# A change to a kernel

A Trainium2 kernel in raw Bass. Each change is traced through the code before it is run; then its result is given, and at the end why.

## The inputs

The reference program's inputs, by name, type and shape:

~~~text
x: float32 [4, 256, 128]
ctx_1024: float32 [4, 1601, 128]
fside_BxSxS2_0: float32 [4, 256, 1601]
mask_Bx1x1xS2_ff0: float32 [4, 1, 1, 1601]
L0_attn_Wqkv: float32 [384, 128]
L0_attn_Wo: float32 [128, 128]
L0_xattn_Wq: float32 [4, 128, 16, 64]
L0_xattn_Wk: float32 [4, 128, 16, 64]
L0_xattn_Wv: float32 [4, 128, 16, 64]
L0_xattn_Wo: float32 [4, 16, 64, 128]
L0_xattn_Wth: float32 [4, 1, 32]
L0_xattn_bth: float32 [4, 32]
L0_xattn_Wto: float32 [4, 32, 1]
L0_xattn_bto: float32 [4, 1]
L0_xattn_Wf1: float32 [4, 128, 512]
L0_xattn_bf1: float32 [4, 512]
L0_xattn_Wf2: float32 [4, 512, 128]
L0_xattn_bf2: float32 [4, 128]
L0_ffn_Wg: float32 [8, 128]
L0_ffn_W1: float32 [8, 256, 128]
L0_ffn_W2: float32 [8, 128, 256]
L0_ffn_W3: float32 [8, 256, 128]
~~~

## The kernel

This version passes the check below. Parts that the changes do not touch are left out, as marked.

~~~python
from contextlib import ExitStack
import concourse.bass as bass
from concourse import mybir
F32 = mybir.dt.float32
F32R = mybir.dt.float32r
ALU = mybir.AluOpType
ACT = mybir.ActivationFunctionType
P = 128
B, S, D, T = 4, 256, 128, 1601
FT = S // P
L, HEADS, HD, HID = 4, 16, 64, 32
STEPS = L * B
PAIRS = HEADS // 2
UNITS = HEADS * FT
TT = -(-T // P)
LAST = T - (TT - 1) * P
TE = T + T % 2
TG = 4
CUT = 1024
FILT, FB = 512, 4
SH, SHD, GH = 16, 8, 4
SG = SH // GH
E, EH, CAP = 8, 256, 128
TOK = B * S
# ... lines 25 to 36 stand in the diff
AT_FINAL = PER_PAIR * (PAIRS - 1 - AHEAD)
AT_FIRST = AT_FINAL + len(flat(FINAL))
AT_SECOND = AT_FIRST + PER_PAIR
TASKS = AT_SECOND + len(flat(SECOND))
# ... lines 41 to 43 left out
NORMS = 2
CHAIN_SA = 3 + 4
CHAIN_STEP = 2 * 4 + 1
def task_number(s, local):
    return OPENED + s * TASKS + local
def opening(emit):
    first = len(START)
# ... lines 51 to 53 left out
def turn_of(s, emit, each_j):
# ... lines 55 to 57 left out
    with each_j(0, (PAIRS - 1 - AHEAD) // 2) as j:
        for half in range(2):
            one(s, 2 * j + AHEAD + half, half, MIDDLE, 2 * PER_PAIR * j + PER_PAIR * half, PER_PAIR * half,
                2 * PER_PAIR * j + PER_PAIR * (half - 1) + qk)
    one(s, PAIRS - 2, 0, MIDDLE, AT_FINAL - PER_PAIR, AT_FINAL - PER_PAIR, AT_FINAL - 2 * PER_PAIR + qk)
    one(s, PAIRS - 1, 1, FINAL, AT_FINAL, AT_FINAL, AT_FINAL - PER_PAIR + qk)
    one(s + 1, 0, 0, MIDDLE, AT_FIRST, AT_FIRST, AT_FINAL + flat(FINAL).index("QK"))
    one(s + 1, 1, 1, SECOND, AT_SECOND, AT_SECOND, AT_FIRST + qk)
# ... lines 66 to 72 stand in the diff
    step, pair = (s, p) if p < PAIRS else (s + 1, p - PAIRS)
    return (step // B * PAIRS + pair) % (L * PAIRS)
def build(nc, d):
    with ExitStack() as ctx:
        def sb(name, shape):
            return ctx.enter_context(nc.sbuf_tensor(name, shape, F32))
        def sem(name):
            return ctx.enter_context(nc.semaphore(name))
        psum = ctx.enter_context(nc.psum_tensor("banks", [P, 8, 512], F32))
        ident = sb("ident", [P, P])
        half = sb("half", [P, 8])
# ... lines 84 to 86 left out
        xs = sb("xs", [P, B, FT, D])
        x_sa = sb("x_sa", [P, B, FT, D])
        dist = sb("dist", [P, 2, FT, T])
        maskb = sb("maskb", [P, T])
        relu = sb("relu", [P, 2, FT, T])
        nb_next = sb("nb_next", [P, FT, T])
        nb_cur = sb("nb_cur", [P, FT, T])
        ctxT = sb("ctxT", [P, 2, 2, TE])
# ... lines 95 to 103 stand in the diff
        bf2 = sb("bf2", [P, D])
        xcur = sb("xcur", [P, FT, D])
        xmid = sb("xmid", [P, FT, D])
        xn = sb("xn", [P, FT, D])
        xnT = sb("xnT", [P, 2, S])
        q_sb = sb("q_sb", [P, 2, S])
# ... lines 110 to 119 stand in the diff
        vv = sb("vv", [P, TILES])
        sd = sb("sd", [P, TILES])
        rs = sb("rs", [P, TILES])
        def sems(*names):
            return [sem(n) for n in names]
# ... lines 125 to 140 stand in the diff
            "sa_pTc", "sa_pv", "sa_on", "sa_oT", "sa_oTc", "sa_y")
        sa_added = sem("sa_added")
        (mo_x, mo_xT, mo_xTc, mo_sc, mo_scc, mo_max, mo_e, mo_w, mo_wT, mo_h, mo_sil, mo_g, mo_y,
         mo_acc, out_ready) = sems(
# ... lines 145 to 148 left out
        sin = flatD1[:, 4 * D:8 * D].rearrange("p (a b) -> p a b", a=FT)
        wqkvT = flatD1[:, 8 * D:11 * D]
        woT = flatD1[:, 11 * D:12 * D]
        cmask = flatD1[:, 12 * D:15 * D]
# ... lines 153 to 159 stand in the diff
        qkT = flatT[:, 1536:2048].rearrange("p (a b) -> p a b", a=2)
        o_sa = flatT[:, 2048:2304].rearrange("p (a b) -> p a b", a=2)
        oT_sa = flatT[:, 2304:2560]
        v_sa = flatT[:, 2560:3072].rearrange("p (i a b) -> p i a b", i=2, a=FT)
# ... lines 164 to 181 left out
        flatP = prob[:, :, :].rearrange("p a b -> p (a b)")
        rooms = ((flatR, 2, 6), (flatP, 0, 3), (flatT, 0, 3), (flatV, 0, 3), (flatC, 0, 3))
        gat = [room[:, i * TOK:(i + 1) * TOK] for room, lo, hi in rooms for i in range(lo, hi)]
        sc8 = flatN[0:E, 0:TOK]
# ... lines 186 to 192 stand in the diff
        wT = sb("wT", [P, TILES, E])
        x_tiles = d["x"].rearrange("b (t p) d -> p b t d", p=P)
        f_tiles = d["fside"].rearrange("b (t p) k -> b p t k", p=P)
        def tiles_of(g):
            return range(4 * g, min(4 * g + 4, TT))
        def rows_of(t):
            return P if t < TT - 1 else LAST
        block = ctx.enter_context(nc.Block())
        def apart(eng):
            eng.sem_inc(carried, 1)
# ... lines 203 to 211 stand in the diff
            for dst, name in ((ident[:], "ident"), (wqkvT, "wqkvT"), (woT, "woT"), (hmask[:], "hmask"),
                              (cmask, "cmask"), (cos, "cos"), (sin, "sin")):
                sp.dma_start(dst, d[name]).then_inc(const_ld, 16)
            for dst, name in ((coef[:, 0], "wth"), (coef[:, 1], "bth"), (negc[:], "wto"), (nbto[:], "bto")):
                sp.dma_start(dst, d[name].to_broadcast(dst.shape)).then_inc(coef_ld, 16)
            sp.dma_start(xs[:], x_tiles).then_inc(x_ld, 16)
            sp.dma_start(maskb[:], d["mask"][0].to_broadcast([P, T])).then_inc(mask_ld, 16)
            sp.dma_start(dist[:, 0], f_tiles[0]).then_inc(dist_ld, 16)
            sp.wait_ge(nmask_done, 1)
            sp.dma_start(maskb[:], d["mask"][1].to_broadcast([P, T])).then_inc(mask_ld, 16)
            for b in range(B):
                if b >= 1:
                    sp.wait_ge(sa_qkv, FT * b)
                sp.dma_start(sa_xT, d["xT"][b]).then_inc(xT_ld, 16)
            sp.wait_ge(x_written, B)
            sp.wait_ge(dist_ld, 16)
# ... lines 228 to 270 stand in the diff
                        sp.dma_start(dist[:, s % 2], f_tiles[(s + 2) % B]).then_inc(dist_ld, 16)
                    elif at == AT_FIRST:
# ... lines 273 to 278 stand in the diff
            sp.wait_ge(mo_x, 1)
            sp.dma_start(wgT, d["wgT"]).then_inc(gate_ld, 16)
            for e in range(2):
                sp.dma_start(w13[:, e], d["wexp"][e, :, 0:2 * EH]).then_inc(exp_ld[e], 16)
            sp.dma_start(w2, d["wexp"][:, :, 2 * EH:3 * EH].rearrange("e p c -> p e c")).then_inc(w2_ld, 16)
            for e in range(2, E):
                sp.wait_ge(mo_h, 4 * (e - 1))
                sp.dma_start(w13[:, e % 2], d["wexp"][e, :, 0:2 * EH]).then_inc(exp_ld[e % 2], 16)
            sp.wait_ge(out_ready, 1)
# ... lines 288 to 297 stand in the diff
            nc.gpsimd.memset(ctxT[:, :, :, T:TE], 0.0)
            nc.gpsimd.memset(half[:], 0.5).then_inc(half_set, 1)
            pool.wait_ge(half_set, 1)
# ... lines 301 to 304 left out
            def split_ctxT(s, parity):
                high, low = ctxT[:, parity, 0, 0:T], ctxT[:, parity, 1, 0:T]
                pool.wait_ge(ctxT_ld, 16 * (s + 1))
                nc.gpsimd.tensor_copy(high.bitcast(F32R), ctxT_in[:]).then_inc(ctxT_high, 1)
                pool.wait_ge(ctxT_high, s + 1)
                nc.gpsimd.tensor_tensor(low.bitcast(F32R), ctxT_in[:], high, ALU.subtract).then_inc(ctxT_split, 1)
# ... lines 311 to 314 left out
            with pool.Fori(0, STEPS) as s:
                pool.wait_ge(scores, 2 * UNITS * s + 2)
# ... lines 317 to 322 left out
        def _(pe):
            mat = nc.tensor.matmul
            def turn(out, in_, k=P):
                return nc.tensor.transpose(out, in_, ident[0:k, 0:k])
            pe.wait_ge(const_ld, 16 * 7)
            def sa_project(b):
                pe.wait_ge(xT_ld, 16 * (b + 1))
                if b is not FIRST_BATCH:
                    pe.wait_ge(sa_scored, 2 * GH * SG * b)
# ... lines 332 to 340 left out
            def sa_head_scores(b, g):
                for h in range(GH):
                    pe.wait_ge(sa_qm, GH * (b * SG + g) + h + 1)
# ... lines 344 to 346 left out
            def sa_outputs(b, g):
                group = b * SG + g
                for h in range(GH):
                    pe.wait_ge(sa_exp, GH * group + h + 1)
                    if h >= 2:
                        pe.wait_ge(sa_pTc, GH * group + h - 1)
# ... lines 353 to 355 left out
                pe.wait_ge(sa_pTc, GH * group + GH)
# ... lines 357 to 367 left out
            def sa_batch(b, more):
# ... lines 369 to 377 left out
                pe.wait_ge(sa_on, (b + 1) * SG)
# ... lines 379 to 386 left out
            sa_project(FIRST_BATCH)
            sa_turn(FIRST_BATCH)
            sa_head_scores(FIRST_BATCH, 0)
# ... lines 390 to 396 stand in the diff
                    pe.wait_ge(xn_done, 1 if isinstance(s, int) else
                               NORMS * (s + 1) if kind == "XN1" else NORMS * s + 1)
                    for ft in range(FT):
                        last = turn(ps[:, ft * P:(ft + 1) * P], xn[:, ft, :])
                elif kind in ("Q", "Q0"):
                    pe.wait_ge(w_ld[parity], 16 * (s * (PAIRS // 2) + p // 2 + 1))
                    last = mat(ps[:, 0:S], wpair[:, parity, 0, :], xnT[:, 0], start=True, stop=True)
# ... lines 404 to 421 stand in the diff
                    for i in range(2):
                        f = 2 * int(kind[1]) + i
                        last = mat(ps[:, i * S:(i + 1) * S], wf1[:, f * P:(f + 1) * P], xnT[:, 1],
                                   start=True, stop=True)
                else:
                    ft = int(kind[1]) - 2
                    for f in range(FB):
                        last = mat(ps[:, 0:P], hT[:, f, ft * P:(ft + 1) * P], wf2[:, f, :],
                                   start=(f == 0), stop=(f == FB - 1))
                last.then_inc(mm, 1)
            def unit_scores(s, u, k, parity, qk_task, of_step):
                n = s * UNITS + u
                if qk_task is not None:
                    pe.wait_ge(mm_copied, qk_task + 3)
                for c, (lo, hi) in enumerate(((0, CUT), (CUT, TE))):
                    pe.wait_ge(scored, 2 * n + c + 1)
                    for i, a in enumerate(range(lo, hi, 512)):
# ... lines 439 to 495 stand in the diff
            pe.wait_ge(mo_xTc, 1)
            pe.wait_ge(gate_ld, 16)
            for c in range(2):
                last = mat(psum[0:E, 2 + c, :], wgT, x2T[:, c * 512:(c + 1) * 512], start=True, stop=True)
# ... lines 500 to 512 left out
            pe.wait_ge(mo_g, 4 * E)
# ... lines 514 to 530 left out
        def _(act):
            fun = nc.scalar.activation
            def bias_relu(n, buf, slot):
                act.wait_ge(term_done, n + 1)
                fun(relu[:, buf], slot, ACT.Relu, bias=coef[:, 1, bass.ds(n, 1)],
                    scale=coef[:, 0, bass.ds(n, 1)]).then_inc(relu_done, 1)
            act.wait_ge(coef_ld, 16 * 4)
            act.wait_ge(dist_ld, 16)
            def sa_exps(b, g):
                for h in range(GH):
                    for a in range(2):
                        act.wait_ge(sa_scored, 2 * GH * (b * SG + g) + 2 * h + a + 1)
                        part = s_sa[:, g % 2, h, 0:P] if a == 0 else s_sa[:, g % 2, h, P:3 * P]
                        last = fun(part, part, ACT.Exp, scale=-1.0, bias=nm_sa[:, g % 2, a, h:h + 1],
                                   accum_out=rs_sa[:, g % 2, a, h:h + 1])
                    last.then_inc(sa_exp, 1)
            def sa_batch(b, more):
                for g in range(SG):
# ... lines 549 to 551 left out
                    for h in range(GH):
                        act.wait_ge(sa_pT, GH * group + h + 1)
                        fun(pT_sa[:, h, :], psum[:, 4 + h % 2, 0:3 * P], ACT.Copy).then_inc(sa_pTc, 1)
# ... lines 555 to 562 left out
                bias_relu(i, i, dist[:, 0])
            sa_exps(FIRST_BATCH, 0)
# ... lines 565 to 586 stand in the diff
                for k in range(4):
                    u = 4 * p + k
# ... lines 589 to 598 stand in the diff
            act.wait_ge(mo_max, 1)
            fun(ex8, sc8, ACT.Exp, bias=sm8[:, 0:1]).then_inc(mo_e, 1)
            for i in range(4 * E):
# ... lines 602 to 604 left out
                fun(sil[:, i % 2, :], psum[:, HBANKS[i % 4], :], ACT.Silu).then_inc(mo_sil, 1)
        @block.vector
        def _(dve):
            v = nc.vector
            chain = {"base": 0, "n": 0}
            def link(ins):
                chain["n"] += 1
                ins.then_inc(dve_chain, 1)
                dve.wait_ge(dve_chain, chain["base"] + chain["n"])
            def norm_stats(src, width, before):
# ... lines 615 to 621 left out
                v.tensor_scalar(vv[:, 0:width], mv[:, 0:width, 1], before, None, ALU.add).then_inc(var_ready, 1)
# ... lines 623 to 632 left out
            def bias_term(n, buf, first, tiles=range(FT), out=nb_next):
                if 0 in tiles:
                    dve.wait_ge(relu_done, n + 1)
                    dve.wait_ge(term_done, n + 2)
# ... lines 637 to 641 left out
                if FT - 1 in tiles:
                    last.then_inc(term_done, 1)
# ... lines 644 to 647 left out
            dve.wait_ge(mask_ld, 16)
# ... lines 649 to 653 left out
            def sa_rotate(b):
                dve.wait_ge(sa_qkv, FT * (b + 1))
                for ft in range(FT):
                    ps = psum[:, ft, 0:2 * D]
# ... lines 658 to 663 left out
                v.tensor_tensor(qkr, rot1, rot2, ALU.add).then_inc(sa_rope, 1)
            def sa_mask_queries(g):
                for h in range(GH):
                    v.tensor_scalar(qm[:, g % 2, h, :], qkT[:, 0, :], hmask[:, g * GH + h:g * GH + h + 1], None,
                                    ALU.mult).then_inc(sa_qm, 1)
            def sa_mask_scores(b, g):
                for h in range(GH):
                    dve.wait_ge(sa_scores, GH * (b * SG + g) + h + 1)
# ... lines 672 to 683 left out
            def sa_batch(b, more):
                chain["base"], chain["n"] = after_front + b * CHAIN_SA, 0
                for g in range(SG):
# ... lines 687 to 697 left out
                    v.reciprocal(ri_sa[:], rs_sa[:, g % 2]).then_inc(sa_ri, 1)
                    dve.wait_ge(sa_ri, group + 1)
                    lo, hi = g * GH * SHD, (g + 1) * GH * SHD
                    v.tensor_tensor(o_sa[:, :, lo:hi].rearrange("p a (h c) -> p a h c", c=SHD),
                                    psum[:, 7, 0:2 * GH * SHD].rearrange("p (a h c) -> p a h c", a=2, c=SHD),
                                    ri_sa[:].rearrange("p a (h o) -> p a h o", o=1).to_broadcast([P, 2, GH, SHD]),
                                    ALU.mult).then_inc(sa_on, 1)
# ... lines 705 to 707 left out
                v.tensor_copy(oT_sa, psum[:, 6, 0:S]).then_inc(sa_oTc, 1)
# ... lines 709 to 712 left out
                v.memset(tick[:], 0.0).then_inc(sa_added, 1)
# ... lines 714 to 723 left out
            def copy(kind, s, n, bank, p, parity):
                ps = psum[:, bank, :]
                dve.wait_ge(mm, n + 1)
                if kind[0] == "X":
                    last = v.tensor_copy(xnT[:, int(kind == "XN2")], ps[:, 0:S])
                elif kind in ("Q", "Q0"):
                    for h in range(2):
                        k = slice(h * HD, (h + 1) * HD)
                        last = v.tensor_scalar(q_sb[k, h, :], ps[k, 0:S], -float(HD) ** -0.5, None, ALU.mult)
                elif kind in ("QK", "QK0"):
                    high, low = (qk_sb[:, parity, i].rearrange("p h c -> p (h c)") for i in range(2))
# ... lines 735 to 747 stand in the diff
                elif kind[0] == "H":
                    for i in range(2):
                        f = 2 * int(kind[1]) + i
                        last = v.tensor_scalar(hT[:, f, :], ps[:, i * S:(i + 1) * S], bf1[:, f:f + 1], 0.0,
                                               ALU.add, ALU.max)
# ... lines 753 to 782 stand in the diff
                v.tensor_scalar(maskb[:], maskb[:], -1.0, nbto[:, bass.ds(s, 1)], ALU.mult, ALU.add
                                ).then_inc(nmask_done, 1)
                dve.wait_ge(nmask_done, s + 1)
            def pair(s, p, parity, kind, base, odd, qk_task):
                off = 0
                leads = isinstance(p, int) and p == 0
                if leads:
# ... lines 790 to 796 stand in the diff
                    if normed == 1:
                        dve.wait_ge(x_written, s + 2)
                        source = xs[:, (s + 1) % B]
                    elif normed == 2:
                        dve.wait_ge(mm_copied, base + 2)
# ... lines 802 to 808 left out
                    if normed == 2:
                        dve.wait_ge(ffn_ld, 16 * 4 * s)
                        link(v.tensor_tensor(xmid[:], xcur[:],
# ... lines 812 to 823 stand in the diff
            v.tensor_copy(x_sa[:], xs[:]).then_inc(x_kept, 1)
            norm(B, lambda t: xs[:, 0, t, :], FT, 0.0, 1e-6, lambda t: xn[:, t, :], xn_done)
            dve.wait_ge(term_done, HID + 2)
            v.tensor_copy(nb_cur[:], nb_next[:]).then_inc(nb_copied, 1)
# ... lines 828 to 838 left out
            first = B + 1 + NORMS * STEPS
            dve.wait_ge(x_written, B + STEPS)
            dve.wait_ge(dist_ld, 16 * (STEPS + 2))
            dve.wait_ge(relu_done, HID * (STEPS + 1) + 4 * AHEAD)
            dve.wait_ge(x_kept, 1)
            dve.wait_ge(exped, STEPS * UNITS + 4 * AHEAD)
# ... lines 845 to 852 left out
            v.tensor_copy(x2T, psum[:, 0:2, :].rearrange("p a b -> p (a b)")).then_inc(mo_xTc, 1)
# ... lines 854 to 856 left out
            def gate(i):
                dve.wait_ge(mo_sil, i + 1)
                v.tensor_tensor(gat[i // 2][:, i % 2 * 512:(i % 2 + 1) * 512], sil[:, i % 2, :],
                                psum[:, HBANKS[i % 4] + 1, :], ALU.mult).then_inc(mo_g, 1)
            assert 2 * (CAP // 8) == 4 * E
            for r in range(CAP // 8):
                link(v.max(top8[:], work))
                if r == 0:
                    v.tensor_scalar(sm8[:, 0:1], top8[:, 0:1], -1.0, None, ALU.mult).then_inc(mo_max, 1)
                    v.memset(tick[:], 0.0).then_inc(mo_scc, 1)
                gate(2 * r)
                link(v.match_replace(out=work, in_to_replace=top8[:], in_values=work, imm_value=-BIG))
# ... lines 869 to 874 stand in the diff
            v.tensor_scalar(w8, w8, sm8[:, 2:3], None, ALU.mult).then_inc(mo_w, 1)
            dve.wait_ge(mo_wT, 1)
            link(v.tensor_copy(wT[:], psum[:, 6, 0:TILES * E].rearrange("p (t e) -> p t e", e=E)))
            for e in range(E):
# ... lines 879 to 888 left out
            dve.wait_ge(mo_acc, 2 * E)
            norm(first + 2, lambda t: acc[:, t, :], TILES, 1e-5, 0.0, lambda t: yout[:, t, :], out_ready)
def kernel(**inputs):
# ... lines 892 to 894 left out
    def f(name):
        return np.ascontiguousarray(inputs[name])
    x, ctx = f("x"), f("ctx_1024")
# ... lines 898 to 907 stand in the diff
    pos = np.arange(S, dtype=np.float32)
    freq = np.exp(-np.float32(np.log(10000.0)) * np.arange(0, SHD, 2, dtype=np.float32) / np.float32(SHD))
    angle = np.repeat(pos[:, None] * freq[None, :].astype(np.float32), 2, axis=1)
    sign = np.tile(np.array([-1.0, 1.0], np.float32), SHD // 2)
    wide = lambda a: np.tile(a.astype(np.float32), (1, 2 * SH)).reshape(FT, P, 2 * D).transpose(1, 0, 2)
    upper = np.where(np.arange(P)[None, :] > np.arange(P)[:, None], 1e30, 0.0).astype(np.float32)
    cmask = np.concatenate([upper, np.zeros((P, P), np.float32), upper], axis=1)
# ... lines 915 to 923 stand in the diff
        "bto": f("L0_xattn_bto").reshape(L)[steps].reshape(1, -1),
        "wf1": f("L0_xattn_Wf1"), "wf2": f("L0_xattn_Wf2").reshape(L, FB, P, D).transpose(0, 2, 1, 3),
        "bf1": f("L0_xattn_bf1").reshape(L, FB, P).transpose(0, 2, 1), "bf2": f("L0_xattn_bf2").reshape(L, 1, D),
        "wgT": f("L0_ffn_Wg").T,
# ... lines 928 to 937 left out
~~~

## The check

Each version is built for the chip and then run in the instruction-level simulator with its race detector on. The run must end, and the outputs must be finite and agree with the reference within bounds. A version can fail by a data race, a semaphore race, a deadlock, NaN or inf, wrong values, a read of memory that it has not written, or a refusal by the build. The simulator fills memory that was never written with NaN and refuses most reads of bytes that still belong to an earlier tile.

## Change 1, to the kernel above

~~~diff
--- before.py
+++ after.py
@@ -25,12 +25,18 @@
 TILES = TOK // P
 BIG = 3.0e38
 START = ["XN1", "Q0", "QK0"]
-OPENING = [(None, "VO", "Q"), (None, "QK0"), ("PV",), ("PV",)]
-MIDDLE = [("PV", "VO", "Q"), ("PV", "QK"), ("PV", "OT"), ("PV", "Y")]
-FINAL = [("PV", "VO"), ("PV", "XN1"), ("PV", "Q", "OT"), ("PV", "QK", "Y")]
-SECOND = [("PV", "VO", "Q", "XN2"), ("PV", "QK", "H0"), ("PV", "OT", "H1"), ("PV", "Y", "Y2", "Y3")]
+OPENING = [("Q",), ("QK0",), (), ("PVa",)]
+MIDDLE = [("Q",), ("PVb", "QK"), ("OA", "OB"), ("PVa",)]
+FINAL = [(), ("PVb", "XN1"), ("OA", "OB", "Q"), ("QK", "PVa")]
+SECOND = [("Q", "XN2"), ("PVb", "QK", "H0"), ("OA", "OB", "H1"), ("PVa", "Y2", "Y3")]
 def flat(kind):
-    return [name for slot in kind for name in slot if name]
+    return [name for slot in kind for name in slot]
+GROUPS = 20
+SLOT_AT = (0, 6, 10, 16)
+TURN_AT = ((0, 1, 4, 5), (0, 1, 2, 3), (0, 1, 2, 3), (0, 1, 2, 3))
+VALUE_AT = {0: {2: 2, 3: 3}, 2: {0: 4, 1: 5}}
+def group_number(s, p, k, j):
+    return (s * PAIRS + p) * GROUPS + (SLOT_AT[k] + j - 2)
 AHEAD = 2
 PER_PAIR = len(flat(MIDDLE))
 OPENED = len(START) + len(flat(OPENING)) + PER_PAIR
@@ -66,7 +72,7 @@
 def pair_of(name, p, parity):
     if name in ("Q", "QK", "QK0"):
         return p + 1, 1 - parity
-    if name in ("OT", "Y"):
+    if name in ("OA", "OB", "PVb"):
         return p - 1, 1 - parity
     return p, parity
 def weights_row(s, p):
@@ -95,9 +101,9 @@
         ctxT_in = sb("ctxT_in", [P, T])
         prob = sb("prob", [P, 2, T])
         probT = sb("probT", [P, 2, TT, P])
-        ctxN = sb("ctxN", [P, 2, TT, P])
-        wpair = sb("wpair", [P, 2, 5, P])
-        vo = sb("vo", [P, 2, 2, P])
+        value = sb("value", [P, 2, TT, P])
+        wpair = sb("wpair", [P, 2, 3, P])
+        wo = sb("wo", [P, 2, P])
         wf1 = sb("wf1", [P, FILT])
         wf2 = sb("wf2", [P, FB, D])
         bf1 = sb("bf1", [P, FB])
@@ -110,10 +116,9 @@
         qk_sb = sb("qk_sb", [P, 2, 2, 2, S])
         nmA = sb("nmA", [P, 4])
         nm = sb("nm", [P, 4])
-        rsum = sb("rsum", [P, 4])
+        rsum = sb("rsum", [P, 2, 4])
         rinv = sb("rinv", [P, 4])
-        On = sb("On", [P, 2, 4, P])
-        OT = sb("OT", [P, 4, P])
+        outT = sb("outT", [P, FT, P])
         hT = sb("hT", [P, FB, S])
         bn = sb("bn", [P, TILES, 6])
         mv = sb("mv", [P, TILES, 2])
@@ -125,16 +130,17 @@
         (const_ld, coef_ld, x_ld, xT_ld, out_st) = sems("const_ld", "coef_ld", "x_ld", "xT_ld", "out_st")
         (dist_ld, gate_ld, sa_ri, mo_n, carried) = sems("dist_ld", "gate_ld", "sa_ri", "mo_n", "carried")
         w_ld = sems("w_ld0", "w_ld1")
-        (mask_ld, ctxT_ld, ctxN_ld, ffn_ld) = sems("mask_ld", "ctxT_ld", "ctxN_ld", "ffn_ld")
+        wo_ld = sems("wo_ld0", "wo_ld1")
+        (mask_ld, ctxT_ld, ffn_ld) = sems("mask_ld", "ctxT_ld", "ffn_ld")
         (ctxT_high, ctxT_split, qk_high, x_kept) = sems("ctxT_high", "ctxT_split", "qk_high", "x_kept")
         exp_ld = sems("expert_ld0", "expert_ld1")
         w2_ld = sem("w2_ld")
         (half_set, nmask_done, nb_copied, dve_chain, var_ready, std_ready, x_written,
          xn_done) = sems("half_set", "nmask_done", "nb_copied", "dve_chain", "var_ready",
                          "std_ready", "x_written", "xn_done")
-        (scores, scored, exped, turned, turn_copied, on_done, rinv_done, mm, mm_copied,
+        (scores, scored, exped, turned, turn_copied, rinv_done, mm, mm_copied,
          relu_done, term_done) = sems("scores", "scored", "exped", "turned", "turn_copied",
-                                      "on_done", "rinv_done", "mm", "mm_copied", "relu_done", "term_done")
+                                      "rinv_done", "mm", "mm_copied", "relu_done", "term_done")
         (sa_qkv, sa_rope, sa_turned, sa_qm, sa_scores, sa_scored, sa_exp, sa_pT, sa_pTc,
          sa_pv, sa_on, sa_oT, sa_oTc, sa_y) = sems(
             "sa_qkv", "sa_rope", "sa_turned", "sa_qm", "sa_scores", "sa_scored", "sa_exp", "sa_pT",
@@ -153,7 +159,7 @@
         sa_xT = flatD1[:, 15 * D:17 * D]
         hmask = sb("hmask", [P, SH])
         flatT = probT[:, :, :, :].rearrange("p a b c -> p (a b c)")
-        flatV = ctxN[:, :, :, :].rearrange("p i a b -> p (i a b)")
+        flatV = value[:, :, :, :].rearrange("p i a b -> p (i a b)")
         qkr = flatT[:, 0:512].rearrange("p (a b) -> p a b", a=2)
         rot1 = flatT[:, 512:1024].rearrange("p (a b) -> p a b", a=2)
         rot2 = flatT[:, 1024:1536].rearrange("p (a b) -> p a b", a=2)
@@ -186,7 +192,7 @@
         work = flatN[0:E, TOK:2 * TOK]
         ex8 = flatN[0:E, 2 * TOK:3 * TOK]
         keep = hT[0:E, :, :].rearrange("p a b -> p (a b)")
-        w8 = On[0:E, :, :, :].rearrange("p a b c -> p (a b c)")
+        w8 = ctxT_in[0:E, 0:TOK]
         top8 = sb("top8", [E, 8])
         sm8 = sb("sm8", [E, 4])
         tick = sb("tick", [P, 1])
@@ -203,9 +209,7 @@
         @block.sync
         def _(sp):
             sp.sem_inc(scored, 2)
-            sp.sem_inc(turned, 2 * TG)
             sp.sem_inc(turn_copied, 2)
-            sp.sem_inc(on_done, 4)
             sp.sem_inc(mm_copied, 2)
             sp.sem_inc(term_done, 2)
             sp.sem_inc(sa_added, 1)
@@ -228,43 +232,38 @@
             sp.dma_start(dist[:, 1], f_tiles[1]).then_inc(dist_ld, 16)
             for p in range(2):
                 sp.dma_start(wpair[:, p], d["wpair"][p]).then_inc(w_ld[p], 16)
+                sp.dma_start(wo[:, p], d["wo"][p]).then_inc(wo_ld[p], 16)
             def load_ctxT(s):
                 sp.dma_start(ctxT_in[:], d["ctxT"][s % B]).then_inc(ctxT_ld, 16)
-            def load_ctxN(s, parity):
-                rows = d["ctx"][s % B]
-                whole = (TT - 1) * P
-                sp.dma_start(ctxN[:, parity, 0:TT - 1], rows[0:whole].rearrange("(t p) d -> p t d", p=P)
-                             ).then_inc(ctxN_ld, 16)
-                sp.dma_start(ctxN[0:LAST, parity, TT - 1], rows[whole:T]).then_inc(ctxN_ld, 16)
             def load_ffn(s):
                 layer = s // B % L
                 for dst, name in ((wf1, "wf1"), (wf2, "wf2"), (bf1, "bf1")):
                     sp.dma_start(dst[:], d[name][layer]).then_inc(ffn_ld, 16)
                 sp.dma_start(bf2[:], d["bf2"][layer].to_broadcast([P, D])).then_inc(ffn_ld, 16)
-            def load_weights(s, p, number, half):
+            def load_weights(s, p, half):
+                sp.wait_ge(turned, 4 if isinstance(s, int) and s == 0 and p == 0 else group_number(s, p, 0, 3) + 1)
+                apart(sp)
+                sp.dma_start(wpair[:, half], d["wpair"][weights_row(s, p + 2)]).then_inc(w_ld[half], 16)
+            def load_wo(s, p, number, half):
                 sp.wait_ge(mm, number + 1)
                 apart(sp)
-                sp.dma_start(wpair[:, half], d["wpair"][weights_row(s, p)]).then_inc(w_ld[half], 16)
+                sp.dma_start(wo[:, 1 - half], d["wo"][weights_row(s, p + 1)]).then_inc(wo_ld[1 - half], 16)
             load_ctxT(0)
-            load_ctxN(0, 0)
             load_ffn(0)
             sp.wait_ge(term_done, HID + 3)
             sp.dma_start(maskb[:], d["mask"][2 % B].to_broadcast([P, T])).then_inc(mask_ld, 16)
-            load_weights(0, 2, len(START) + flat(OPENING).index("VO"), 0)
-            load_weights(0, 3, OPENED - PER_PAIR + flat(MIDDLE).index("VO"), 1)
+            load_weights(0, 0, 0)
+            load_weights(0, 1, 1)
+            load_wo(0, 1, OPENED - PER_PAIR + flat(MIDDLE).index("OB"), 1)
             with sp.Fori(0, STEPS) as s:
                 starts = [PER_PAIR * i for i in range(PAIRS - AHEAD)] + [AT_FIRST, AT_SECOND]
                 for i, at in enumerate(starts):
                     name = FINAL if at == AT_FINAL else SECOND if at == AT_SECOND else MIDDLE
-                    load_weights(s, AHEAD + i + 2, task_number(s, at + flat(name).index("VO")), i % 2)
-                    if i == 0:
+                    load_weights(s, AHEAD + i, i % 2)
+                    if at == AT_FINAL:
                         sp.wait_ge(ctxT_split, s + 1)
                         apart(sp)
                         load_ctxT(s + 1)
-                    elif i == 1:
-                        sp.wait_ge(mm, task_number(s, 0))
-                        apart(sp)
-                        load_ctxN(s + 1, (s + 1) % 2)
                     elif i == 2:
                         sp.wait_ge(relu_done, HID * (s + 1))
                         apart(sp)
@@ -273,6 +272,7 @@
                         sp.wait_ge(term_done, HID * (s + 2) + 3)
                         apart(sp)
                         sp.dma_start(maskb[:], d["mask"][(s + 3) % B].to_broadcast([P, T])).then_inc(mask_ld, 16)
+                    load_wo(s, AHEAD + i, task_number(s, at + flat(name).index("OB")), i % 2)
                 sp.wait_ge(x_written, B + s + 1)
                 apart(sp)
                 load_ffn(s + 1)
@@ -288,10 +288,11 @@
             sp.dma_start(d["out"].rearrange("b (t p) d -> p (b t) d", p=P), yout).then_inc(out_st, 16)
             sp.wait_ge(out_st, 16)
             sp.wait_ge(ctxT_ld, 16 * (STEPS + 1))
-            sp.wait_ge(ctxN_ld, 16 * 2 * (STEPS + 1))
             sp.wait_ge(ffn_ld, 16 * 4 * (STEPS + 1))
             for ld in w_ld:
                 sp.wait_ge(ld, 16 * (STEPS * PAIRS // 2 + 2))
+            sp.wait_ge(wo_ld[0], 16 * (STEPS * PAIRS // 2 + 2))
+            sp.wait_ge(wo_ld[1], 16 * (STEPS * PAIRS // 2 + 1))
             sp.wait_ge(mask_ld, 16 * (STEPS + 3))
         @block.gpsimd
         def _(pool):
@@ -390,7 +391,7 @@
             with pe.Fori(0, B - 1) as b:
                 sa_batch(b, True)
             sa_batch(B - 1, False)
-            def task(kind, s, n, bank, p, parity):
+            def task(kind, s, n, bank, p, parity, of_task=None):
                 ps = psum[:, bank, :]
                 pe.wait_ge(mm_copied, n + (2 if kind in ("Q0", "QK0") else 1))
                 if kind[0] == "X":
@@ -404,18 +405,15 @@
                 elif kind in ("QK", "QK0"):
                     last = mat(ps, wpair[:, parity, 1, :], q_sb[:, :, :].rearrange("p h c -> p (h c)"),
                                start=True, stop=True)
-                elif kind == "VO":
-                    last = mat(ps[:, 0:2 * P], wpair[:, parity, 2, :],
-                               wpair[:, parity, 3:5, :].rearrange("p h c -> p (h c)"), start=True, stop=True)
-                elif kind == "OT":
-                    pe.wait_ge(on_done, 4 + s * UNITS + 4 * (p + 1))
-                    for k in range(4):
-                        last = turn(ps[:, k * P:(k + 1) * P], On[:, parity, k, :])
-                elif kind == "Y":
+                elif kind in ("OA", "OB"):
+                    h = int(kind == "OB")
+                    k = slice(h * HD, (h + 1) * HD)
+                    if h == 0:
+                        pe.wait_ge(wo_ld[parity], 16 * (s * (PAIRS // 2) + p // 2 + 1))
+                        pe.wait_ge(mm_copied, of_task + 3)
                     for ft in range(FT):
-                        for h in range(2):
-                            last = mat(ps[:, ft * P:(ft + 1) * P], OT[:, 2 * h + ft, :], vo[:, parity, h, :],
-                                       start=(h == 0), stop=(h == 1))
+                        last = mat(ps[:, ft * P:(ft + 1) * P], outT[k, ft, :], wo[k, parity, :],
+                                   start=True, stop=True)
                 elif kind[0] == "H":
                     if kind == "H0":
                         pe.wait_ge(ffn_ld, 16 * 4 * s)
@@ -439,57 +437,96 @@
                         z = min(a + 512, hi)
                         for part, (qp, cp) in enumerate(((1, 0), (0, 1), (0, 0))):
                             last = mat(psum[:, 2 * c + i, 0:z - a],
-                                       qk_sb[:, parity, qp, k // 2, (k % 2) * P:(k % 2 + 1) * P].bitcast(F32R),
+                                       qk_sb[:, parity, qp, k % 2, (k // 2) * P:(k // 2 + 1) * P].bitcast(F32R),
                                        ctxT[:, of_step, cp, a:z].bitcast(F32R),
                                        start=(part == 0), stop=(part == 2))
                     last.then_inc(scores, 1)
-            def unit_turn(s, u, k, groups):
-                n = s * UNITS + u
+            def unit_turn(s, p, k, groups):
+                buf = (k - 1) % 2
                 for g in groups:
                     if g == 0:
-                        pe.wait_ge(exped, n + 1)
-                    pe.wait_ge(turn_copied, TG * n + g + 1)
+                        pe.wait_ge(exped, s * UNITS + 4 * p + k)
+                    number = group_number(s, p, k, TURN_AT[k][g])
+                    pe.wait_ge(turn_copied, number + 1)
                     for i, t in enumerate(tiles_of(g)):
                         m = rows_of(t)
-                        last = turn(psum[0:m, 4 + g % 2, i * P:(i + 1) * P], prob[:, k % 2, t * P:t * P + m])
+                        last = turn(psum[0:m, 4 + g % 2, i * P:(i + 1) * P], prob[:, buf, t * P:t * P + m])
                     last.then_inc(turned, 1)
-            def unit_pv(s, u, k, number, bank, of_step):
-                n = s * UNITS + u
-                pe.wait_ge(turn_copied, TG * (n + 1) + 2)
-                pe.wait_ge(mm_copied, number + 1)
-                for t in range(TT):
+            def value_tiles(s, number, parity, g):
+                pe.wait_ge(turn_copied, number + 1)
+                for i, t in enumerate(tiles_of(g)):
                     m = rows_of(t)
-                    last = mat(psum[:, bank, 0:P], probT[0:m, k % 2, t, :], ctxN[0:m, of_step, t, :],
-                               start=(t == 0), stop=(t == TT - 1))
-                last.then_inc(mm, 1)
+                    last = mat(psum[0:m, 4 + g % 2, i * P:(i + 1) * P], ctxT_in[:, t * P:t * P + m],
+                               wpair[:, parity, 2, :], start=True, stop=True)
+                last.then_inc(turned, 1)
+            def both_pv(number, bank, parity, tiles):
+                for t in tiles:
+                    m = rows_of(t)
+                    for h in range(2):
+                        last = mat(psum[h * HD:(h + 1) * HD, bank, 0:P], value[0:m, parity, t, h * HD:(h + 1) * HD],
+                                   probT[0:m, h, t, :], start=(t == 0), stop=(t == TT - 1))
+                if TT - 1 in tiles:
+                    last.then_inc(mm, 1)
             def pair(s, p, parity, kind, base, odd, qk_task):
                 off = 0
                 leads = isinstance(p, int) and p == 0
+                pv_task = None
                 for k in range(4):
                     u = 4 * p + k
                     if leads and k == 0:
                         pe.wait_ge(ctxT_split, s + 1)
                     unit_scores(s, u, k, parity, qk_task if k == 0 else None, s % 2)
-                    if kind is not OPENING or k >= 1:
-                        unit_turn(s, u - 1, (k - 1) % 4, (0, 1))
-                    if kind[k][0]:
-                        if leads and k == 2:
-                            pe.wait_ge(ctxN_ld, 32 * (s + 1))
-                        unit_pv(s, u - 2, (k - 2) % 4, base + off, 6 + (odd + off) % 2,
-                                (s + 1) % 2 if leads and k < 2 else s % 2)
+                    names = list(kind[k])
+                    if names and names[0] == "QK" and k == 3:
+                        task("QK", s, base + off, 6 + (odd + off) % 2, *pair_of("QK", p, parity))
                         off += 1
-                    if kind is not OPENING or k >= 1:
-                        unit_turn(s, u - 1, (k - 1) % 4, (2, 3))
-                    for name in kind[k][1:]:
-                        task(name, s, base + off, 6 + (odd + off) % 2, *pair_of(name, p, parity))
+                        names = names[1:]
+                    turns = kind is not OPENING or k >= 1
+                    if names and names[0] in ("PVa", "PVb"):
+                        pv_task = base + off
+                        bank, at = 6 + (odd + off) % 2, pair_of(names[0], p, parity)[1]
+                        pe.wait_ge(mm_copied, pv_task + 1)
+                        slot = k - 1
+                        pe.wait_ge(turn_copied, group_number(s, p, slot, TURN_AT[slot][3]) + 3)
+                        both_pv(pv_task, bank, at, range(0, 8))
+                        unit_turn(s, p, k, (0, 1))
+                        both_pv(pv_task, bank, at, range(8, TT))
+                        unit_turn(s, p, k, (2, 3))
                         off += 1
+                        names = names[1:]
+                    elif turns:
+                        unit_turn(s, p, k, (0, 1))
+                    if k == 0:
+                        for g in (2, 3):
+                            value_tiles(s, g if kind is OPENING else group_number(s, p, 0, VALUE_AT[0][g]), parity, g)
+                        if turns:
+                            unit_turn(s, p, k, (2, 3))
+                    for name in names:
+                        task(name, s, base + off, 6 + (odd + off) % 2, *pair_of(name, p, parity), of_task=pv_task)
+                        off += 1
+                        if name == "OB":
+                            unit_turn(s, p, k, (2, 3))
+                    if k == 2:
+                        if "OB" not in kind[k]:
+                            unit_turn(s, p, k, (2, 3))
+                        if kind is FINAL:
+                            pe.wait_ge(ctxT_ld, 16 * (s + 2))
+                        for g in (0, 1):
+                            value_tiles(s, group_number(s, p, 2, VALUE_AT[2][g]), 1 - parity, g)
+                    elif k == 1 and "PVb" not in kind[k]:
+                        unit_turn(s, p, k, (2, 3))
+            pe.wait_ge(ctxT_ld, 16)
+            pe.wait_ge(w_ld[0], 16)
+            pe.wait_ge(sa_pTc, GH * B * SG)
+            for g in (0, 1):
+                value_tiles(0, g, 0, g)
             for i, name in enumerate(START):
                 task(name, -1, i, 6 + i % 2, PAIRS, 0)
             opening(pair)
             with pe.Fori(0, STEPS) as s:
                 turn_of(s, pair, pe.Fori)
             pe.wait_ge(mo_x, 1)
-            pe.wait_ge(turn_copied, TG * (STEPS * UNITS + 4 * AHEAD - 1) + 2)
+            pe.wait_ge(turn_copied, group_number(STEPS, 1, 3, 3) + 3)
             for t in range(TILES):
                 last = turn(psum[:, t // 4, t % 4 * P:(t % 4 + 1) * P], x2[:, t, :])
             last.then_inc(mo_xT, 1)
@@ -565,22 +602,27 @@
             with act.Fori(0, B - 1) as b:
                 sa_batch(b, True)
             sa_batch(B - 1, False)
-            def unit_exp(s, u, k):
+            def unit_exp(s, u, k, parity):
                 n = s * UNITS + u
                 act.wait_ge(scored, 2 * n + 4)
                 fun(prob[:, k % 2, :], prob[:, k % 2, :], ACT.Exp, scale=-1.0, bias=nm[:, k:k + 1],
-                    accum_out=rsum[:, k:k + 1]).then_inc(exped, 1)
-            def unit_copy(s, u, k, groups):
-                n = s * UNITS + u
+                    accum_out=rsum[:, parity, k:k + 1]).then_inc(exped, 1)
+            def unit_copy(s, p, k, groups):
+                buf = (k - 1) % 2
                 for g in groups:
-                    act.wait_ge(turned, TG * (n + 2) + g + 1)
-                    if g == 0:
-                        act.wait_ge(on_done, n + 3)
+                    act.wait_ge(turned, group_number(s, p, k, TURN_AT[k][g]) + 1)
                     ts = tiles_of(g)
                     m = rows_of(ts[-1])
-                    fun(probT[0:m, k % 2, ts[0]:ts[-1] + 1, :],
+                    fun(probT[0:m, buf, ts[0]:ts[-1] + 1, :],
                         psum[0:m, 4 + g % 2, 0:len(ts) * P].rearrange("p (t q) -> p t q", q=P), ACT.Copy
                         ).then_inc(turn_copied, 1)
+            def value_copy(number, parity, g):
+                act.wait_ge(turned, number + 1)
+                ts = tiles_of(g)
+                m = rows_of(ts[-1])
+                fun(value[0:m, parity, ts[0]:ts[-1] + 1, :],
+                    psum[0:m, 4 + g % 2, 0:len(ts) * P].rearrange("p (t q) -> p t q", q=P), ACT.Copy
+                    ).then_inc(turn_copied, 1)
             def pair(s, p, parity, kind, base, odd, qk_task):
                 if isinstance(p, int) and p == 0:
                     act.wait_ge(dist_ld, 16 * (s + 2))
@@ -589,10 +631,18 @@
                     turned_before = kind is not OPENING or k >= 1
                     bias_relu((s + 1) * HID + u, k % 2, dist[:, (s + 1) % 2])
                     if turned_before:
-                        unit_copy(s, u - 1, (k - 1) % 4, (0, 1))
-                    unit_exp(s, u, k)
+                        unit_copy(s, p, k, (0, 1))
+                    if k == 0:
+                        for g in (2, 3):
+                            value_copy(g if kind is OPENING else group_number(s, p, 0, VALUE_AT[0][g]), parity, g)
+                    unit_exp(s, u, k, parity)
                     if turned_before:
-                        unit_copy(s, u - 1, (k - 1) % 4, (2, 3))
+                        unit_copy(s, p, k, (2, 3))
+                    if k == 2:
+                        for g in (0, 1):
+                            value_copy(group_number(s, p, 2, VALUE_AT[2][g]), 1 - parity, g)
+            for g in (0, 1):
+                value_copy(g, 0, g)
             opening(pair)
             with act.Fori(0, STEPS) as s:
                 turn_of(s, pair, act.Fori)
@@ -735,13 +785,21 @@
                     v.tensor_copy(high.bitcast(F32R), ps).then_inc(qk_high, 1)
                     dve.wait_ge(qk_high, s * PAIRS + p + 1)
                     last = v.tensor_tensor(low.bitcast(F32R), ps, high, ALU.subtract)
-                elif kind == "VO":
-                    last = v.tensor_copy(vo[:, parity], ps[:, 0:2 * P].rearrange("p (h c) -> p h c", h=2))
-                elif kind == "OT":
-                    last = v.tensor_copy(OT[:], ps.rearrange("p (k c) -> p k c", k=4))
-                elif kind == "Y":
-                    before = xs[:, s % B] if isinstance(p, int) and p == 0 else xcur[:]
-                    last = v.tensor_tensor(xcur[:], before, ps[:, 0:S].rearrange("p (a c) -> p a c", a=2), ALU.add)
+                elif kind in ("PVa", "PVb"):
+                    last = v.tensor_copy(outT[:, int(kind == "PVb"), :], ps[:, 0:P])
+                elif kind in ("OA", "OB"):
+                    h = int(kind == "OB")
+                    if h:
+                        dve.wait_ge(mm_copied, n + 2)
+                        apart(dve)
+                    dve.wait_ge(rinv_done, s * PAIRS + p + 1)
+                    apart(dve)
+                    for ft in range(FT):
+                        first = isinstance(p, int) and p == 0 and h == 0
+                        before = xs[:, s % B, ft] if first else xcur[:, ft]
+                        last = v.scalar_tensor_tensor(out=xcur[:, ft], in0=ps[:, ft * P:(ft + 1) * P],
+                                                      scalar=rinv[:, 2 * ft + h:2 * ft + h + 1], in1=before,
+                                                      op0=ALU.mult, op1=ALU.add)
                 elif kind in ("Y2", "Y3"):
                     ft = int(kind[1]) - 2
                     last = v.tensor_tensor(xs[:, (s + B - 1) % B, ft], xmid[:, ft], ps[:, 0:P], ALU.add)
@@ -753,30 +811,24 @@
                 last.then_inc(mm_copied, 1)
                 if kind == "Y3":
                     v.memset(tick[:], 0.0).then_inc(x_written, 1)
-            def unit_add(s, u, k, ends):
-                n = s * UNITS + u
-                dve.wait_ge(turned, TG * (n + 1))
+            def unit_add(s, p, k, opens):
+                n = s * UNITS + 4 * p + k
+                if not opens:
+                    slot, of = ((k - 1), p) if k else (3, p - 1)
+                    dve.wait_ge(turned, group_number(s, of, slot, TURN_AT[slot][3]) + 1)
                 for c, (lo, hi) in enumerate(((0, CUT), (CUT, T))):
                     dve.wait_ge(scores, 2 * n + c + 1)
                     if c == 1:
-                        if ends:
-                            o = (k - 2) % 4
-                            dve.wait_ge(exped, n - 1)
-                            v.reciprocal(rinv[:, o:o + 1], rsum[:, o:o + 1]).then_inc(rinv_done, 1)
                         dve.wait_ge(scored, 2 * n + 3)
                     apart(dve)
                     v.tensor_tensor_reduce(
                         out=prob[:, k % 2, lo:hi],
                         in0=psum[:, 2 * c:2 * c + 2, :].rearrange("p a b -> p (a b)")[:, 0:hi - lo],
-                        in1=nb_cur[:, k % 2, lo:hi], scale=1.0, scalar=BIG if c == 0 else nmA[:, k:k + 1],
+                        in1=nb_cur[:, k // 2, lo:hi], scale=1.0, scalar=BIG if c == 0 else nmA[:, k:k + 1],
                         op0=ALU.add, op1=ALU.min, accum_out=(nmA if c == 0 else nm)[:, k:k + 1]).then_inc(scored, 1)
-            def unit_norm(s, u, k, number, bank, parity):
-                n = s * UNITS + u
-                dve.wait_ge(mm, number + 1)
-                dve.wait_ge(rinv_done, n + 1)
-                v.tensor_scalar(On[:, parity, k, :], psum[:, bank, 0:P], rinv[:, k:k + 1], None, ALU.mult
-                                ).then_inc(mm_copied, 1)
-                v.memset(tick[:], 0.0).then_inc(on_done, 1)
+            def invert_sums(s, p, parity):
+                dve.wait_ge(exped, s * UNITS + 4 * p)
+                v.reciprocal(rinv[:], rsum[:, 1 - parity, :]).then_inc(rinv_done, 1)
             def negate_mask(s):
                 dve.wait_ge(term_done, HID * s + 2)
                 dve.wait_ge(mask_ld, 16 * (s + 1))
@@ -790,7 +842,9 @@
                     negate_mask(s + 1)
                 for k in range(4):
                     u = 4 * p + k
-                    unit_add(s, u, k, kind[k][0] == "PV")
+                    unit_add(s, p, k, kind is OPENING and k == 0)
+                    if k == 1 and kind is not OPENING:
+                        invert_sums(s, p, parity)
                     term = ((s + 1) * HID + u, k % 2, leads and k == 0)
                     out = nb_cur if kind is FINAL and k == 3 else nb_next
                     normed = k == 0 and {id(FINAL): 1, id(SECOND): 2}.get(id(kind), 0)
@@ -812,12 +866,8 @@
                                              bf2[:].rearrange("p (o c) -> p o c", o=1).to_broadcast([P, FT, D]),
                                              ALU.add))
                     for name in kind[k]:
-                        if name == "PV":
-                            unit_norm(s, u - 2, (k - 2) % 4, base + off, 6 + (odd + off) % 2,
-                                      parity if k >= 2 else 1 - parity)
-                        elif name:
-                            copy(name, s, base + off, 6 + (odd + off) % 2, *pair_of(name, p, parity))
-                        off += 1 if name else 0
+                        copy(name, s, base + off, 6 + (odd + off) % 2, *pair_of(name, p, parity))
+                        off += 1
                     bias_term(*term, [1], out)
             chain["base"], chain["n"] = after_sa, 0
             dve.wait_ge(x_written, B)
@@ -869,6 +919,8 @@
                 gate(2 * r + 1)
             link(v.tensor_tensor(keep, work, sc8, ALU.not_equal))
             dve.wait_ge(mo_e, 1)
+            dve.wait_ge(ctxT_ld, 16 * (STEPS + 1))
+            dve.wait_ge(ctxT_split, STEPS + 1)
             link(v.tensor_tensor_reduce(out=w8, in0=ex8, in1=keep, scale=1.0, scalar=0.0, op0=ALU.mult,
                                         op1=ALU.add, accum_out=sm8[:, 1:2]))
             link(v.reciprocal(sm8[:, 2:3], sm8[:, 1:2]))
@@ -898,10 +950,7 @@
     Wq, Wk, Wv, Wo = (f("L0_xattn_W" + c) for c in "qkvo")
     by_pair = lambda w: w.reshape(L, D, PAIRS, P).transpose(0, 2, 1, 3)
     turned = lambda w: w.reshape(L, D, PAIRS, P).transpose(0, 2, 3, 1)
-    wo_apart = np.zeros((L, PAIRS, 2, HD, 2, D), np.float32)
-    for h in range(2):
-        wo_apart[:, :, h, :, h, :] = Wo.reshape(L, PAIRS, 2, HD, D)[:, :, h]
-    wpair = np.concatenate([by_pair(Wq), turned(Wk), turned(Wv), wo_apart.reshape(L, PAIRS, P, 2 * D)], axis=3)
+    wpair = np.concatenate([by_pair(Wq), turned(Wk), by_pair(Wv)], axis=3)
     steps = [s // B % L for s in range(STEPS + 2)]
     W1, W3, W2 = f("L0_ffn_W1"), f("L0_ffn_W3"), f("L0_ffn_W2")
     W2T = W2.transpose(0, 2, 1).reshape(E, 2, P, D).transpose(0, 2, 1, 3).reshape(E, P, 2 * D)
@@ -915,9 +964,9 @@
     hmask = np.where(np.arange(P)[:, None] // SHD == np.arange(SH)[None, :], -float(SHD) ** -0.5, 0.0)
     arrays = {
         "x": x, "xT": x.transpose(0, 2, 1), "fside": f("fside_BxSxS2_0"),
-        "mask": f("mask_Bx1x1xS2_ff0").reshape(B, 1, T), "ctxT": ctx.transpose(0, 2, 1), "ctx": ctx,
+        "mask": f("mask_Bx1x1xS2_ff0").reshape(B, 1, T), "ctxT": ctx.transpose(0, 2, 1),
         "wqkvT": f("L0_attn_Wqkv").T, "woT": f("L0_attn_Wo").T,
-        "wpair": wpair.reshape(L * PAIRS, P, 5, P),
+        "wpair": wpair.reshape(L * PAIRS, P, 3, P), "wo": Wo.reshape(L * PAIRS, P, D),
         "wth": f("L0_xattn_Wth").reshape(L, HID)[steps].reshape(1, -1),
         "bth": f("L0_xattn_bth")[steps].reshape(1, -1),
         "wto": f("L0_xattn_Wto").reshape(L, HID)[steps].reshape(1, -1),
~~~

### Trace

1. The hunks, in order.
- Schedules: MIDDLE 6 tasks, FINAL 7, SECOND 11, OPENING 3. New `GROUPS`, `SLOT_AT`, `TURN_AT`, `VALUE_AT`, `group_number`.
- `pair_of`: OA, OB and PVb go to the previous pair.
- Buffers: `ctxN` becomes `value`, `wpair` has 3 parts, new `wo`, `rsum` doubled, `outT` replaces `On`/`OT`.
- Semaphores: `wo_ld` added; `ctxN_ld` and `on_done` removed; the initial increment of `turned` dropped.
- `w8` moves to `ctxT_in`.
- SP: `load_weights` waits on `turned`, `load_wo` is new, `load_ctxT` moves to AT_FINAL.
- PE: OA/OB tasks, `value_tiles`, `both_pv`, a new `pair` order.
- ACT: `value_copy`, renumbered `unit_copy`.
- DVE: PV and OA/OB copies, `invert_sums`, a new wait in `unit_add`.
- Host: `wpair` and `wo` arrays.

2. Numbers: TT=13, LAST=65, UNITS=32, PER_PAIR=6, OPENED=12, AT_FINAL=30, AT_FIRST=37, AT_SECOND=43, TASKS=54. Local and global parity agree for banks 6 and 7 if the left-out `one` passes the parity through; that line is not printed.

3. Group numbers. Do PE's `turned` counts match? Value groups 0,1 come first, then 2,3 in the opening's slot 0. Slot 1 starts at `group_number(0,0,1,0)` = 6-2 = 4. A full pair runs 6+4+6+4 = 20. Within slots 0 and 2 the emission order is turns 0,1, values 2,3, turns 2,3, and turns 0..3, values 0,1. Banks 4 and 5 alternate throughout. With `turn_copied` starting at 2, `number + 1` means group number-2 has been copied. This closes.

4. First value tiles: who wrote their inputs? PE waits `ctxT_ld` 16 and `w_ld[0]` 16. SP issues both loads after `sp.wait_ge(x_written, B)`, so self-attention is behind them. `value` and banks 4,5 are then free of earlier self-attention use that precedes `x_written`.

5. `both_pv`: the two heads write partitions 0:64 and 64:128 of one bank. The Trainium skill's PSUM page says groups in different quadrants of a bank are independent, so the two `start` flags do not clear each other. PVa waits `group_number(s,p,2,3)+3`, so slot 2's turns and the pair's values have been copied. `probT` tiles 0..7 are read before turns 0,1 of slot 3 are issued, and ACT overwrites only after `turned`. The TensorE page has matmuls complete in program order, so that reuse is safe. Tile 12 uses 65 rows on every side.

6. `ctxT_in` reload at AT_FINAL, i=5, p=7. The preceding `load_weights(s, 7, 1)` waits `turned` for value group 3 of pair 7, the last reader for step s; `ctxT_split` covers Pool. PE's `pe.wait_ge(ctxT_ld, 16 * (s + 2))` then guards the next step's tiles. For `w8`, DVE's copy of the last PVa waits on an `mm` that follows the last value tile.

7. `wo`: OB in pair p reads `wo[1-half]`, and `load_wo` then refills it with row p+1. Loads: wo_ld[0] 1+1+64 = 66, wo_ld[1] 1+64 = 65; the final waits ask for 66 and 65. For p=-1 in step s+1 the PE wait is 16*4*(s+1), pair 7's load. `wpair` is refilled after value group 3, which follows its Q and QK.

8. OA/OB on DVE: in0 in PSUM, scalar and in1 in SBUF, so there is one PSUM tensor. OB waits `mm_copied` n+2, so OA's sum into `xcur` is complete. `rinv_done` at `s * PAIRS + p + 1` matches one `invert_sums` per later pair. PE's OA waits `of_task + 3`, so PVb, and PVa before it, have been copied into `outT`. OA and OB use different row tiles but alternate banks.

9. Deadlock: in the opening with k=1, `unit_add` asks `turned` ≥ 5-2+1 = 4, which the four value groups give. PE slot 2 needs DVE slot 1's PVb copy, which needs only slot 0 groups. No cycle appears.

10. Q to QK. QK reads `q_sb`, which DVE's copy of Q writes. The task wait is `pe.wait_ge(mm_copied, n + (2 if kind in ("Q0", "QK0") else 1))`, with 2 put in at the start. For plain QK, n+1 guarantees that tasks up to n-2 have been copied.
- OPENING: Q is 3, QK0 is 4; n+2 = 6 covers task 3.
- MIDDLE: Q, PVb, QK; Q is n-2, covered.
- SECOND: Q, XN2, PVb, QK; Q is n-3, covered.
- FINAL: PVb, XN1, OA, OB, Q, QK, PVa. Q is base+4, QK base+5. In step 0, base = 12+30 = 42: Q is 46, QK is 47. The wait is `mm_copied` ≥ 48, so 46 copies, tasks 0..45. Task 46, Q itself, is not included.

11. Does another wait on PE between Q and that QK imply Q's copy? After Q in slot 2, PE runs turns 2,3 and values, waiting on `turn_copied` and `ctxT_ld`. ACT's copies there follow `unit_exp` of unit 2, which needs `scored` from DVE's slot 2 `unit_add`. That `unit_add` precedes the `copy` loop in DVE's slot. Slot 3's `unit_scores` waits `scored` ≥ 2n+1 and 2n+2, which with the initial 2 means unit n-1 = unit 2, again before Q's copy. Its `qk_task` is None for k=3. ACT's slot 3 `bias_relu` needs only the term of slot 1. The printed QK branch has no wait of its own. Nothing orders DVE's writes `q_sb[k, h, :]` before PE's read of `q_sb`.

12. Is the pair earlier ordered through parity? `q_sb` has shape [P, 2, S], where the 2 is the head, so there is no second buffer. The old FINAL had OT and PV between Q and QK, so n+1 was enough there; the new one makes them neighbours without the QK0 wait.

13. Weighing: steps 3 to 9 show orderings that hold on the printed lines. Step 11 is an unordered write and read of `q_sb`, first met in step 0's FINAL pair. It is unordered on every schedule; by timing, DVE may or may not finish first, but the detector looks for order. A data race is the forecast.

Verdict before the run: it fails with a data race (chance of passing: 7 in 100).

### Result

The version failed with a data race.

~~~text
RaceCondition: Single-core race (core 0)
READ(q_sb) without proper synchronization with prior op WRITE(q_sb) which is DVE instruction #799, but this READ is only synchronized with DVE instructions through #798.
Prior Instruction I-7246 : DVE TensorScalarPtr wait:S[mm]>=R[DVE_tmp_7237] out=[dt.float32@q_sb_set:[[512, 64], [1, 256]]] in=[dt.float32@banks_set+3072:[[4096, 64], [1, 256]], -0.125] op0=AluOpType.mult reverse0=False op1=AluOpType.bypass reverse1=False apply_transpose=False is_tensor_scalar_addr=False is_scalar_tensor_tensor=False is_tensor_tensor_scan=False negate_second_output=False 
Current Instruction I-2942 :  PE Matmult wait:S[mm_copied]>=R[PE_tmp_2939] out=[dt.float32@banks_set+3584:[[4096, 128], [1, 512]]] in=[dt.float32@q_sb_set:[[512, 128], [1, 512]], dt.float32@wpair_set+128:[[768, 128], [1, 128]]] start_tensor_calc=True stop_tensor_calc=True tile_size=(128, 128) tile_position=(0, 0)  update:S[mm]++1
~~~

## Trying a fix

Steps 10 and 11 found it: offset 3072 is bank 6, FINAL's Q; 3584 is bank 7, its QK. I-2942 is synchronized through DVE #798, while I-7246, #799, writes `q_sb`. Only this QK directly follows its Q, so its slot 3 branch must require task n-1's copy.

~~~diff
--- before.py
+++ after.py
@@ -479,4 +479,5 @@
                     names = list(kind[k])
                     if names and names[0] == "QK" and k == 3:
+                        pe.wait_ge(mm_copied, base + off + 2)
                         task("QK", s, base + off, 6 + (odd + off) % 2, *pair_of("QK", p, parity))
                         off += 1
~~~

With two initial counts, `base + off + 2` requires every copy before QK, including both head writes of Q. DVE makes those copies in slot 2, from tasks already issued by PE, so the wait should close no cycle. XN1 to Q, XN2 to H0 and H1 to Y2 each keep a task between and are covered. The remaining risk is a hidden second fault, in the column-split `both_pv` or the left-out lines. Chance of passing: 77 in 100.

The patched version passed the check.

The run confirms that the wait closes the `q_sb` race and shows no second fault in the simulator; the patched version was not run on a chip. The patch is a cure: the wait asks for Q's own copy. It gives up PE's freedom to run slot 3's QK during that copy, and keeps the schedules. Two claims are too wide. "Only this QK directly follows its Q": QK0 does too, already with n+2. "DVE makes those copies in slot 2": PVb and XN1 are copied in slot 1.

## Why change 1 failed

A wait on `mm_copied` proves only the copies it counts: with n+1 the task just before is always left out, so a consumer that directly follows its producer needs n+2, or another wait that covers that copy. Before the change, the tasks between Q and QK supplied that distance. The rule rests on the message and the Trainium skill's architecture page: engines synchronize only through semaphores. A chip could read a stale or half-written `q_sb` (not run).

The trace in hindsight. Step 10 decided it, with the right task numbers and wait value, and step 11 excluded other waits.

Step 11 is false in one place: "After Q in slot 2, PE runs turns 2,3 and values". In FINAL, `if name == "OB":` issues turns 2,3 before Q; only the `ctxT_ld` wait and value groups 0,1 follow Q in that slot. The conclusion stands, since the value groups wait on ACT copies that need no copy of Q.

Step 2 rested on the left-out `one`, and step 4 on left-out self-attention lines, so step 13 is too wide in saying that steps 3 to 9 hold on the printed lines. The message's banks support step 2 for this pair.

To carry over. When a change reorders or removes tasks behind a counted wait with lag, recount for every schedule which tasks the wait covers, and check that a consumer placed directly after its producer gets the larger count or another wait that covers its producer.
